# A change to a kernel

A Trainium2 kernel in raw Bass. Each change is traced through the code before it is run; then its result is given, and at the end why.

## The inputs

From the reference program:

~~~python
kernel_name = 'mk_cond_resid_d4_seqx_r4_1ca3c1'
~~~

The reference program's inputs, by name, type and shape:

~~~text
x: float32 [32, 64, 1024]
itok_B_0_15: int32 [32]
itok_B_2_6: int32 [32]
itok_B_78_3631: int32 [32]
itok_B_0_31: int32 [32]
L0_cond_weights: float32 [16, 64, 64]
L1_cond_W_gate: float32 [2752, 1024]
L1_cond_W_up: float32 [2752, 1024]
L1_cond_W_down: float32 [1024, 2752]
L1_cond_A_gate: float32 [1, 16, 16, 1024]
L1_cond_B_gate: float32 [1, 16, 2752, 16]
L1_cond_A_up: float32 [1, 16, 16, 1024]
L1_cond_B_up: float32 [1, 16, 2752, 16]
L1_cond_A_down: float32 [1, 16, 16, 2752]
L1_cond_B_down: float32 [1, 16, 1024, 16]
L2_cond_log_dt: float32 [64]
L2_cond_C: float32 [64, 64, 2]
L2_cond_log_A_real: float32 [64, 64]
L2_cond_A_imag: float32 [64, 64]
L2_cond_D: float32 [64]
L3_cond_weights: float32 [32, 64, 64]
L3_cond_biases: float32 [32, 1, 64]
~~~

## The kernel

This version passes the check below. Parts that the changes do not touch are left out, as marked.

~~~python
from contextlib import ExitStack
import concourse.bass as bass
import numpy as np
from concourse import mybir
ALU = mybir.AluOpType
ACT = mybir.ActivationFunctionType
F32 = mybir.dt.float32
F32R = mybir.dt.float32r
I32 = mybir.dt.int32
P = 128
B, C, T = 32, 64, 1024
F, RANK = 2752, 16
NCOND, NLORA, NSUBJ = 16, 16, 32
NST = 64
NCH = 4
CB = B // NCH
TOK = CB * C
KB = T // P
PAIRS = B // 2
CP = CB // 2
# ... lines 21 to 23 left out
GU = 2 * FULL + 1
D0 = 12
HB = CB // 2
HT = TOK // 2
AD0_U, REST_U, AD1_U, DOWN0A_U, AD2_U, DOWN0B_U = range(2 + 2 * FULL, 8 + 2 * FULL)
AD_UNITS = {AD0_U: (0, 8), AD1_U: (8, 15), AD2_U: (15, FB)}
# ... lines 30 to 32 left out
assert REST * 2 == P and HB * RANK * 2 == P and DOWN1_U % 2 == 0 and TOK == 512
LS = 32
KROW = T + P
TRING, URING = 4, 4
ROUND = 1.5 * 2.0 ** 23
LN2_HI, LN2_LO = 0.693359375, -2.12194440e-4
CONSTS_WBD, CONSTS = 3, 14
# ... lines 40 to 45 stand in the diff
          d_skip, w3, bias, out):
    ctx = ExitStack()
    with ctx:
        def sem(name):
            return ctx.enter_context(nc.semaphore(name))
        def dram(name, shape):
            return nc.dram_tensor(name, shape, F32).ap()
        agu_of = dram("agu_of_batches", (NCH, P, CB * 2 * KB * RANK))
        ad_of = dram("ad_of_batches", (NCH, P, CB, FB * RANK))
        bgu_of = dram("bgu_of_batches", (NCH, HB * RANK, GU + 1, 2, P))
        bd_of = dram("bd_of_batches", (NCH, HB * RANK, KB, 2, P))
        x1_dram = dram("x1_dram", (NCH, P, KB, TOK))
        k_dram = dram("k_dram", (C, KROW))
        base = (nc.sbuf_base + 63) // 64 * 64
        def place(at, items):
            tiles = []
            for name, shape, dt in items:
                tiles.append(nc.alloc_sbuf_tensor_at(name, shape, dt, offset=at))
                at += (int(np.prod(shape[1:])) * 4 + 63) // 64 * 64
            assert at <= nc.sbuf_usable_end, (at, nc.sbuf_usable_end)
            return tiles, at
        (ids, ident, wbd, mask4, len_i, len_f, mask, bcol, ug), at = place(base, [
            ("ids", [1, 4, B], I32), ("ident", [P, P], F32), ("wbd", [P, PAIRS, P], F32),
            ("mask4", [P, HB], F32),
            ("len_i", [P, B], I32), ("len_f", [P, B], F32),
            ("mask", [P, KB, B], F32), ("bcol", [P, PAIRS], F32), ("ug", [P, URING, KB, B], F32)])
        (jj, ph, e_last, dd, kzero), at = place(at, [
            ("jj", [P, LS], F32), ("ph", [P, 1], F32), ("e_last", [LS, 1], F32), ("dd", [LS, C], F32),
            ("kzero", [C, P], F32)])
# ... lines 75 to 78 left out
        (x1out, spare), at = place(x1out_base, [
            ("x1out", [P, 2, TOK], F32), ("spare", [P, KB - 5, TOK], F32)])
        (xlo, xhi), raw_base = place(at, [("xlo", [P, KB, TOK], F32R), ("xhi", [P, KB, TOK], F32R)])
        (x1s,), end = place(stage_base, [("x1s", [P, NCH, KB, TOK], F32)])
# ... lines 83 to 87 left out
        (act_hi, act_lo), at = place(act_base, [
            ("act_hi", [P, FB, TOK], F32R), ("act_lo", [P, FULL, TOK], F32R)])
        small = "aim cre cim adt w1 w2 adt32 wc tmp th s1 c1 sh em er ei n2 qr qi cr ci al be".split()
        (uu, ux, *sm), at = place(act_base + TAIL * TOK * 4, [
            ("uu", [P, C, LS], F32), ("ux", [P, C, LS], F32)] + [("s4_" + n, [P, C], F32) for n in small])
        assert at <= act_base + FB * TOK * 4
        s = dict(zip(small, sm))
        (vv, ue, ex_x, ex_k, ex_r, ex_p, ex_t, ex_i), at = place(act_base + (FB + TAIL) * TOK * 4, [
            ("vv", [P, C, LS], F32), ("ue", [P, C, LS], F32)] + [
            (n, [P, 2, C], I32 if n == "ex_i" else F32) for n in "ex_x ex_k ex_r ex_p ex_t ex_i".split()])
        assert at <= act_base + (FB + FULL) * TOK * 4
# ... lines 99 to 119 stand in the diff
        kp = sem("kernel_step_pe")
        kzero_ready = sem("kzero_ready")
        k_stored = sem("k_stored")
        silu_table = sem("silu_table")
        x_in = [sem(f"x_in{q}") for q in range(CP)]
        l0_done = sem("l0_done")
        l0_hi = sem("l0_hi")
        l0_lo = sem("l0_lo")
# ... lines 128 to 137 left out
        res_step = sem("res_step")
        x1_ready = sem("x1_ready")
        x1_stored = [sem(f"x1_stored{i}") for i in range(2)]
        mask_ready = sem("mask_ready")
        w3_in = sem("w3_in")
        w3_ready = sem("w3_ready")
        x1_in = sem("x1_in")
        toep_in = [sem(f"toep_in{i}") for i in range(TRING)]
        ug_ready = sem("ug_ready")
        toep_ready = sem("toep_ready")
        conv_done = sem("conv_done")
# ... lines 149 to 157 stand in the diff
        def nth(c, u):
            return c * US + (u // 2 + 1)
        xr = x.rearrange("(c q p) t -> c p q t", c=NCH, q=CP)
        outr = out.rearrange("(n p) t -> n p t", p=P)
        def split_views(u):
            i = u % 2
            if u < 2:
                r = raw[:, i, 0:KB, :].rearrange("p a b -> p (a b)").rearrange(
                    "p (b g k r) -> p g b k r", b=HB, g=2, r=RANK)
                v = [t[:, i, 0:KB, :].rearrange("p k (g b r) -> p g b k r", g=2, r=RANK) for t in (whi, wlo)]
                return [(r[:, g], v[0][:, g], v[1][:, g]) for g in range(2)]
            if u in AD_UNITS:
                k0, k1 = AD_UNITS[u]
                n = k1 - k0
# ... lines 172 to 178 left out
        def _(sp):
            def load_x(c):
                for q in range(CP):
                    if not (isinstance(c, int) and c == 0):
                        sp.wait_ge(l0_done, (c - 1) * CP + q + 1)
                    sp.dma_start(xn[:, q, :], xr[c, :, q, :]).then_inc(x_in[q], 16)
            def load_unit(c, u, parts):
                i = u % 2
                sp.wait_ge(lo_done[i], nth(c, u))
                for dst, src in parts:
                    sp.dma_start(dst, src).then_inc(raw_in[i], 16)
            def flat(i, a, b):
                return raw[:, i, :, :].rearrange("p a b -> p (a b)")[:, a:b]
            def load_b(i, k, of, block):
                n = of.shape[1] if block is None else 2
                src = of if block is None else of[:, bass.ds(block, 1), :, :].rearrange("p o f m -> p (o f) m")
                for rows in (slice(0, 64), slice(64, P)):
                    sp.dma_start(raw[rows, i, k:k + n, :], src).then_inc(raw_in[i], 16)
# ... lines 197 to 216 stand in the diff
                        sp.dma_start(raw[:, g, 0:KB, :], wgu[2 * f + g]).then_inc(raw_in[g], 16)
                        load_b(g, KB, bgu_of[c], 2 * f + g)
                def load_a_down(u):
                    k0, k1 = AD_UNITS[u]
                    w = (k1 - k0) * RANK
                    dst = flat(u % 2, 0, CB * w).rearrange("p (b w) -> p b w", w=w)
                    load_unit(c, u, [(dst[:, a:b, :], ad_of[c, :, a:b, k0 * RANK:k1 * RANK])
                                     for a, b in ((0, 3), (3, 6), (6, CB))])
                def load_down_a(i, lb):
                    for k in range(0, D0, D0 // 3):
                        sp.dma_start(raw[:, i, k:k + D0 // 3, :],
                                     wd[lb, :, k:k + D0 // 3, :]).then_inc(raw_in[i], 16)
                def load_down_b(i, lb):
                    sp.dma_start(raw[:, i, 0:FB - D0, :], wd[lb, :, D0:FB, :]).then_inc(raw_in[i], 16)
                    load_b(i, FB - D0, bd_of[c], lb)
                if first:
                    sp.wait_ge(gathered, CB * 2 * 16)
# ... lines 234 to 245 left out
                else:
                    sp.wait_ge(l0_done, NCH * CP)
                    for i in range(2):
                        sp.wait_ge(x1_stored[i], 16 + 16 * (NCH - 1) * KB // 2)
                    sp.dma_start(x1s[:, 0, :, :], x1_dram[0]).then_inc(x1_in, 16)
                def load_down(lb):
                    for i, load in enumerate((load_down_a, load_down_b)):
                        sp.wait_ge(lo_done[i], nth(c, DOWN1_U) + lb - 1)
# ... lines 254 to 258 left out
                for lb in (1, 2):
                    load_down(lb)
                sp.wait_ge(t_ready, 1 + NCH * 5)
                sp.wait_ge(act_done, 1 + NCH * FB)
                sp.dma_start(x1s[:, 1, :, :], x1_dram[1]).then_inc(x1_in, 16)
                with sp.Fori(3, KB) as lb:
                    load_down(lb)
            for row, src in enumerate((cond, lora, subj)):
                sp.dma_start(ids[0:1, row, :], src).then_inc(ids_in, 16)
            load_x(0)
            gather_a_0()
            chunk(0, True, False)
            with sp.Fori(1, NCH - 1) as c:
# ... lines 272 to 278 stand in the diff
                sp.dma_start(rtoep[:, j, :], kt[h]).then_inc(toep_in[j], 16)
            load_x1(0, KB - 2)
            load_x1(KB - 2, KB - 1)
            sp.wait_ge(k_stored, 32)
            for i in range(2):
                sp.wait_ge(lo_done[i], 1 + NCH * US)
# ... lines 285 to 287 left out
            sp.wait_ge(unit_done[1], 1 + NCH * US)
            for j in range(RAW_TILES, TRING):
                load_toep(j, j)
            with sp.Fori(1, C // TRING) as g:
                for j in range(TRING):
# ... lines 293 to 299 stand in the diff
        @block.gpsimd
        def _(pool):
            made = [0]
            def const(ins):
                ins.then_inc(consts, 1)
                made[0] += 1
                pool.wait_ge(consts, made[0])
# ... lines 307 to 309 left out
            const(pool.memset(wbd[:, :, :], 0.0))
            const(pool.memset(ident[:, :], 0.0))
            select(ident[:, :], ALU.not_equal, 1.0, 0, [[-1, P]], 1)
            assert made[0] == CONSTS_WBD
            wv = wbd[:, :, :].rearrange("p n (g d) -> p n g d", g=2)
            def gather_w(n, g, key_row, table, landed):
                k = pool.value_load(ids[0:1, key_row, bass.ds(2 * n + g, 1)], min_val=0,
                                    max_val=table.shape[0] - 1)
                pool.dma_start(wv[64 * g:64 * g + 64, bass.ds(n, 1), g, :],
                               table[bass.ds(k, 1)].rearrange("o c d -> c o d")).then_inc(landed, 16)
                return k
            def add_identity(n0, n1):
                w = wbd[:, n0:n1, :]
                return pool.tensor_tensor(w, w, ident[:, :].unsqueeze(1).to_broadcast([P, n1 - n0, P]), ALU.add)
            def gather_b_gate_up(c, half, b, k, landed):
                pool.dma_start(bgu_of[c, bass.ds(b * RANK, RANK), :, half, :], bgu[k]).then_inc(landed, 16)
            def lora_key(c, half, b):
                return pool.value_load(ids[0:1, 1, bass.ds(c * CB + b + half * HB, 1)], min_val=0,
                                       max_val=NLORA - 1)
            def gather_lora(c, half, b, gate_up, down):
                k = lora_key(c, half, b)
                wa = 2 * KB * RANK
                rows = bass.ds(b * RANK, RANK)
                if gate_up:
                    pool.dma_start(agu_of[c, :, bass.ds((b + half * HB) * wa, wa)],
                                   agu[k]).then_inc(gathered, 16)
                    gather_b_gate_up(c, half, b, k, gathered)
                if down:
                    pool.dma_start(ad_of[c, :, b + half * HB, :], ad[k]).then_inc(gathered, 16)
# ... lines 339 to 359 stand in the diff
            const(pool.memset(ph[C:P, :], 0.0))
            const(pool.memset(e_last[:, :], 0.0))
            select(e_last[:, :], ALU.not_equal, 1.0, 1 - LS, [[0, 1]], 1)
            assert made[0] == CONSTS
            pool.memset(kzero[:, :], 0.0).then_inc(kzero_ready, 1)
# ... lines 365 to 372 stand in the diff
            pool.wait_ge(gathered, CB * 2 * 16)
            pool.wait_ge(kzero_ready, 1)
            pool.dma_start(k_dram[:, T:KROW], kzero[:, :]).then_inc(k_stored, 16)
            pool.wait_ge(kg, KG_K)
            pool.dma_start(k_dram[:, 0:T].rearrange("h (a j) -> a h j", j=LS),
                           ksb[:, :, :]).then_inc(k_stored, 16)
            with pool.Fori(1, NCH) as c:
                for half in range(2):
                    with pool.Fori(0, HB) as b:
                        gather_lora(c, half, b, True, True)
                pool.wait_ge(gathered, (c * CB * 4 + CB * 2) * 16)
            pool.iota(mask[:, :, :], pattern=[[P, KB], [0, B]], base=0, channel_multiplier=1,
                      allow_small_or_imprecise_dtypes=True).then_inc(mask_ready, 1)
            pool.wait_ge(l0_done, NCH * CP)
            with pool.Fori(0, PAIRS) as n:
                for g in range(2):
                    k = gather_w(n, g, 2, w3, w3_in)
                    pool.dma_start(bcol[64 * g:64 * g + 64, bass.ds(n, 1)],
                                   bias[bass.ds(k, 1), :].rearrange("o d -> d o")).then_inc(w3_in, 16)
            pool.wait_ge(w3_in, 2 * 16 * B)
            add_identity(0, PAIRS).then_inc(w3_ready, 1)
            pool.wait_ge(x1_in, 16 * 5)
            pool.wait_ge(x1_ready, CREDIT_X1 + NCH * KB)
            x1h = x1s[:, :, :, :].rearrange("p c l (b h) -> p l c b h", h=C)
            with pool.Fori(0, C // URING) as g:
                for j in range(URING):
# ... lines 399 to 404 stand in the diff
            act.wait_ge(consts, 1)
# ... lines 406 to 425 stand in the diff
                fn(ux[:, :, :], ux[:, :, :], ACT.Sin, TWO_PI)
            def sines_of_step():
                act.wait_ge(kg, KG_TH)
# ... lines 429 to 441 left out
            def hi(c, u):
                i = u % 2
                n = nth(c, u)
                act.wait_ge(raw_in[i], n * 48)
                act.wait_ge(unit_done[i], n)
                for r, w_hi, _ in split_views(u):
                    ins = act.activation(w_hi, r, ACT.Copy)
                ins.then_inc(hi_done[i], 1)
            act.activation(silu[0:1, 0:1], ids[0:1, 0, 0:1].bitcast(F32), ACT.Silu).then_inc(silu_table, 1)
            act.wait_ge(silu_table, 1)
            def chunk(c, first, last):
# ... lines 453 to 464 stand in the diff
                                  x1out[:, 1, :]).then_inc(x1_stored[1], 16)
                def width_block(f, after_gate=None, after_up=None):
                    for g, more in ((0, after_gate), (1, after_up)):
                        act.wait_ge(raw_in[g], (nth(c, 2) + f) * 48)
                        act.wait_ge(unit_done[g], nth(c, 2) + f)
                        act.activation(whi[:, g, 0:KB + 2, :], raw[:, g, 0:KB + 2, :],
                                       ACT.Copy).then_inc(hi_done[g], 1)
# ... lines 472 to 475 left out
                    act.activation(silu[:, :], ps[:, GATE, :], ACT.Silu).then_inc(silu_done, 1)
                if first:
# ... lines 478 to 488 left out
                act.activation(silu[0:REST, :], ps[0:REST, GATE, :], ACT.Silu).then_inc(silu_done, 1)
                hi(c, AD2_U)
                hi(c, DOWN0B_U)
                def store(lb, par):
                    if last:
                        return
                    act.wait_ge(x1_ready, c * KB + lb + (1 + CREDIT_X1))
                    act.dma_start(x1_dram[c, :, lb, :], x1out[:, par, :]).then_inc(x1_stored[par], 16)
                with act.Fori(0, KB // 2 - 1) as h:
                    for par in range(2):
                        for i in range(2):
# ... lines 500 to 502 left out
                            act.activation(whi[:, i, :, :], raw[:, i, :, :], ACT.Copy).then_inc(hi_done[i], 1)
                        store(h * 2 + par, par)
                hi(c, UNITS - 2)
                hi(c, UNITS - 1)
                store(KB - 2, 0)
                if not last:
                    hi(c + 1, 0)
            chunk(0, True, False)
            with act.Fori(1, NCH - 1) as c:
                chunk(c, False, False)
            chunk(NCH - 1, False, True)
            act.wait_ge(unit_done[1], 1 + NCH * US)
            with act.Fori(0, C // TRING) as g:
                for j in range(TRING):
# ... lines 517 to 529 stand in the diff
                for k in range(first, first + nblk):
                    for n, (wt, r) in enumerate(((whi, r_hi), (whi, r_lo), (wlo, r_hi))):
                        ins = pe.matmul(bank, wt[:, w, k, :], r(k), start=start and k == first and n == 0,
                                        stop=stop and k == first + nblk - 1 and n == 2)
                return ins
            def s4d_kernel():
                pe.wait_ge(kg, KG_UV)
                per_bank = 512 // LS
                for h in range(C):
                    hb = h % per_bank
                    ins = pe.matmul(ps[0:LS, 4 + h // per_bank, hb * LS:(hb + 1) * LS], uu[:, h, :],
# ... lines 541 to 552 stand in the diff
                                        wbd[:, bass.ds(c * CP + q, 1), :].rearrange("p o d -> p (o d)"),
                                        start=True, stop=True)
                    ins.then_inc(l0_done, 1)
                pe.wait_ge(x1_ready, c * KB + CREDIT_X1)
                for u in range(2):
                    pe.wait_ge(l0_lo, c * CP + 2 * u + 2)
                    pe.wait_ge(lo_done[u], nth(c, u) + 1)
                    t0 = u * TOK // 2
                    products(ps[:, DOWN + u, 0:TOK // 2], u, KB, lambda k: xhi[:, k, t0:t0 + TOK // 2],
                             lambda k: xlo[:, k, t0:t0 + TOK // 2], True, True).then_inc(unit_done[u], 1)
                def x_hi(k):
                    return xhi[:, k, :]
                def x_lo(k):
                    return xlo[:, k, :]
                def lora_b(bank, w, k, g, stop=True):
                    for half in range(2):
                        for n, wt in enumerate((whi, wlo)):
                            ins = pe.matmul(bank[:, half * HT:half * HT + HT], wt[:, w, k + half, :],
                                            t_hl[:, g, half, :], start=False, stop=stop and half == 1 and n == 1)
                    return ins
                def width_block(f):
# ... lines 574 to 577 left out
                    lora_b(ps[:, GATE, :], 0, KB, 0).then_inc(unit_done[0], 1)
# ... lines 579 to 581 left out
                    lora_b(ps[:, UP, :], 1, KB, 1).then_inc(unit_done[1], 1)
# ... lines 583 to 588 left out
                def a_down(u):
                    k0, k1 = AD_UNITS[u]
                    pe.wait_ge(act_done, c * FB + k1 + 1)
                    pe.wait_ge(lo_done[u % 2], nth(c, u) + 1)
                    for k in range(k0, k1):
                        for half in range(2):
                            w = (whi, wlo)[half][:, u % 2, k - k0, :]
                            cols = slice(half * HT, half * HT + HT)
                            ins = pe.matmul(ps[:, TDB + half, 0:HT], w, act_hi[:, k, cols], start=k == 0,
                                            stop=k == FULL)
                            if k < FULL:
                                ins = pe.matmul(ps[0:P // 2, TDB + half, 0:HT], w[:, 0:P // 2],
                                                act_lo[:, k, cols], start=False, stop=False)
                    ins.then_inc(unit_done[u % 2], 1)
                def rests():
# ... lines 604 to 608 left out
                    lora_b(ps[:, GATE, :], i, KB + 2, 1).then_inc(unit_done[i], 1)
                def down_a(i, par, lb, n):
                    pe.wait_ge(x1_ready, c * KB + lb + (CREDIT_X1 - 1))
# ... lines 612 to 639 left out
            with pe.Fori(0, C // TRING) as g:
                for j in range(TRING):
# ... lines 642 to 645 left out
                    y = ps[:, j % 2, 0:KB * B]
                    u = ug[:, j % URING, :, :].rearrange("p l b -> p (l b)")
                    for d in range(KB):
                        ins = pe.matmul(y[:, d * B:], toep[:, j, d * P:(d + 1) * P], u[:, 0:(KB - d) * B],
                                        start=d == 0, stop=d == KB - 1)
                    ins.then_inc(conv_done, 1)
            pe.wait_ge(x2_done, C + CREDIT_Y)
# ... lines 653 to 674 stand in the diff
                dve.sem_inc(lo_done[i], 1)
                dve.sem_inc(unit_done[i], 1)
                dve.sem_inc(x1_stored[i], 16)
            dve.sem_inc(silu_done, 1)
# ... lines 679 to 682 left out
            dve.sem_inc(x1_ready, CREDIT_X1)
# ... lines 684 to 687 left out
            def did(ins):
                ins.then_inc(kg, 1)
                step[0] += 1
            def after(n=None):
                dve.wait_ge(kg, step[0] if n is None else n)
            def per_h(t):
                return t[:, :].unsqueeze(2).to_broadcast([P, C, LS])
            powers = jj[:, :].unsqueeze(1).to_broadcast([P, C, LS])
# ... lines 696 to 703 stand in the diff
                did(ts(te, ke, ROUND, -ROUND, ALU.add, ALU.add))
                after()
                did(ts(ke, te, -126.0, 127.0, ALU.max, ALU.min))
                after()
                did(stt(re_, ke, -LN2_HI, xe, ALU.mult, ALU.add))
                after()
                did(stt(re_, ke, -LN2_LO, re_, ALU.mult, ALU.add))
                did(ts(te, ke, 127.0, 2.0 ** 23, ALU.add, ALU.mult))
                after()
                did(dve.tensor_copy(ex_i[:, :, :], te))
                did(ts(pe_, re_, 1 / 5040, None, ALU.mult))
# ... lines 715 to 754 left out
            def v_angles():
                did(tt(vv[:, :, :], per_h(s["w1"]), powers, ALU.mult))
                after()
                did(ts(vv[:, :, :], vv[:, :, :], ph[:, 0:1], None, ALU.add))
                after()
                did(ts(ve[:, :, :], vv[:, :, :], ROUND, -ROUND, ALU.add, ALU.add))
                after()
            def v_angles_to_turns_and_u_exponents():
                did(tt(vv[:, :, :], vv[:, :, :], ve[:, :, :], ALU.subtract))
                assert step[0] == KG_V, step
                after()
                did(tt(ue[:, :, :], per_h(s["adt32"]), powers, ALU.mult))
                assert step[0] == KG_UE, step
            def v_exponents():
# ... lines 769 to 775 stand in the diff
                did(tt(a("sh"), a("sh"), a("sh"), ALU.mult))
                did(tt(a("n2"), a("ea"), a("ea"), ALU.mult))
                did(tt(a("cr"), a("aim"), a("aim"), ALU.mult))
                after()
                did(dve.reciprocal(a("tmp"), a("tmp")))
                did(tt(a("n2"), a("n2"), a("cr"), ALU.add))
# ... lines 782 to 786 left out
                did(stt(a("ei"), a("em"), 1.0, a("s1"), ALU.add, ALU.mult))
# ... lines 788 to 835 left out
            def f32(t):
                return t.bitcast(F32)
            def lo(c, u):
                i = u % 2
                dve.wait_ge(hi_done[i], nth(c, u))
                for r, w_hi, w_lo in split_views(u):
                    ins = tt(w_lo, r, f32(w_hi), ALU.subtract)
                ins.then_inc(lo_done[i], 1)
            TS0 = 0
            TSC = 10
            def lora_t_gate_up(c, u):
# ... lines 847 to 849 left out
                tt(t32[:, cols].rearrange("p (b n) -> p b n", n=C),
                   ps[:, DOWN + u, 0:HT].rearrange("p (b n) -> p b n", n=C),
                   mask4[:, :].unsqueeze(2).to_broadcast([P, HB, C]), ALU.mult).then_inc(t_step, 1)
# ... lines 853 to 856 left out
                for g in range(2):
                    mine, other = slice(64 * g, 64 * g + 64), slice(64 - 64 * g, P - 64 * g)
                    dve.wait_ge(t_step, n + 2 + g)
                    tt(t_hl[other, g, u, :], t32[mine, cols], f32(t_hl[mine, g, u, :]),
                       ALU.subtract).then_inc(t_ready, 1)
            def lora_t_down(c):
# ... lines 863 to 866 left out
                dve.tensor_copy(halves, ps[64:P, TDB:TDB + 2, 0:HT]).then_inc(t_step, 1)
                dve.wait_ge(t_step, n + 1)
                tt(halves, halves, ps[0:64, TDB:TDB + 2, 0:HT], ALU.add).then_inc(t_step, 1)
# ... lines 870 to 876 left out
                tt(t_hl[64:P, 0, :, :], halves, f32(t_hl[0:64, 0, :, :]), ALU.subtract).then_inc(t_ready, 1)
            full = slice(0, P)
            def gate_up(c, f, rows, up):
# ... lines 880 to 882 left out
                tt(act32[rows, :], silu[rows, :], up, ALU.mult).then_inc(mul_done, 1)
                dve.wait_ge(mul_done, n + 2)
                if rows == full:
                    a_hi, a_lo = (t[:, bass.ds(f, 1), :].rearrange("p o t -> p (o t)") for t in (act_hi, act_lo))
                else:
                    a_hi, a_lo = act_hi[rows, FULL, :], act_hi[REST:P, FULL, :]
                dve.tensor_copy(a_hi, act32[rows, :]).then_inc(act_hi_done, 1)
                dve.wait_ge(act_hi_done, n + 1)
                tt(a_lo, act32[rows, :], f32(a_hi), ALU.subtract).then_inc(act_done, 1)
# ... lines 892 to 915 stand in the diff
                lo(c, 2)
                for u in range(2):
                    dve.wait_ge(unit_done[u], nth(c, u) + 1)
                    lora_t_gate_up(c, u)
                lo(c, 3)
                if first:
                    step_exponents_and_angles()
                def width_block(f):
                    for g in range(2):
                        dve.wait_ge(hi_done[g], nth(c, 2) + f)
                        tt(wlo[:, g, 0:KB + 2, :], raw[:, g, 0:KB + 2, :], f32(whi[:, g, 0:KB + 2, :]),
                           ALU.subtract).then_inc(lo_done[g], 1)
# ... lines 928 to 939 left out
                with dve.Fori(TAIL + 1 if first else 1, FULL) as f:
                    width_block(f)
                lo(c, AD0_U)
                dve.wait_ge(unit_done[1], nth(c, REST_U - 2) + 1)
                gate_up(c, FULL - 1, full, ps[:, UP, :])
                lo(c, REST_U)
                lo(c, AD1_U)
                lo(c, DOWN0A_U)
                gate_up(c, FULL, slice(0, REST), ps[REST:P, GATE, :])
                lo(c, AD2_U)
                lo(c, DOWN0B_U)
                dve.wait_ge(unit_done[0], nth(c, AD2_U) + 1)
# ... lines 952 to 957 stand in the diff
                        for i in range(2):
                            dve.wait_ge(hi_done[i], nth(c, DOWN1_U) + lb)
                            tt(wlo[:, i, :, :], raw[:, i, :, :], f32(whi[:, i, :, :]),
# ... lines 961 to 968 stand in the diff
                residual(c, KB - 1, 1, last)
            chunk(0, True, False)
            with dve.Fori(1, NCH - 1) as c:
                chunk(c, False, False)
            dve.tensor_copy(len_f[:, :], len_i[:, :]).then_inc(mask_ready, 1)
            dve.wait_ge(mask_ready, 2)
            tt(mask[:, :, :], mask[:, :, :], len_f[:, :].unsqueeze(1).to_broadcast([P, KB, B]),
               ALU.is_lt).then_inc(mask_ready, 1)
            chunk(NCH - 1, False, True)
            dve.wait_ge(mask_ready, 3)
            dve.wait_ge(x1_in, 16 * 5)
            x1h = x1s[:, :, :, :].rearrange("p c l (b h) -> p l c b h", h=C)
            with dve.Fori(0, C // 2) as g:
                for j in range(2):
# ... lines 983 to 985 left out
                    tt(yv[:, j, :, :], ps[:, j, 0:KB * B].rearrange("p (l b) -> p l b", b=B), mask[:, :, :],
                       ALU.mult).then_inc(y_done, 1)
                    dve.wait_ge(y_done, h + (1 + CREDIT_Y))
# ... lines 989 to 1002 stand in the diff
           L2_cond_D, L3_cond_weights, L3_cond_biases):
    import concourse.bacc as bacc
    from concourse.bass_utils import run_bass_kernel_spmd
    n = np.asarray
    cut = FULL * P
    def gate_up_blocks(gate, up, axis_rows):
        g, u = gate[:, :cut].reshape(-1, FULL, P), up[:, :cut].reshape(-1, FULL, P)
        return np.stack([g, u], 2).reshape(-1, 2 * FULL, P)
    wg, wu = n(L1_cond_W_gate).T, n(L1_cond_W_up).T
    w = np.concatenate([gate_up_blocks(wg, wu, T), np.concatenate([wg[:, cut:], wu[:, cut:]], 1)[:, None]], 1)
    wgu = w.reshape(KB, P, GU, P).transpose(2, 1, 0, 3)
    bg = n(L1_cond_B_gate)[0].transpose(0, 2, 1).reshape(NLORA * RANK, F)
    bu = n(L1_cond_B_up)[0].transpose(0, 2, 1).reshape(NLORA * RANK, F)
    zero = np.zeros((NLORA * RANK, REST), np.float32)
    bgu = np.concatenate([gate_up_blocks(bg, bu, 0).reshape(NLORA * RANK, -1), bg[:, cut:], zero, zero,
                          bu[:, cut:]], 1).reshape(NLORA, RANK, GU + 1, P)
    a = np.stack([n(L1_cond_A_gate)[0], n(L1_cond_A_up)[0]], 1)
    agu = a.reshape(NLORA, 2, RANK, KB, P).transpose(0, 4, 1, 3, 2).reshape(NLORA, P, -1)
# ... lines 1021 to 1043 left out
~~~

## The check

Each version is built for the chip and then run in the instruction-level simulator with its race detector on. The run must end, and the outputs must be finite and agree with the reference within bounds. A version can fail by a data race, a semaphore race, a deadlock, NaN or inf, wrong values, a read of memory that it has not written, or a refusal by the build. The simulator fills memory that was never written with NaN and refuses most reads of bytes that still belong to an earlier tile.

## Change 1, to the kernel above

~~~diff
--- before.py
+++ after.py
@@ -40,6 +40,7 @@
 TAIL = FULL // 2 + 1
 KG_TH, KG_U, KG_V, KG_UE, KG_VE = 23, 32, 36, 37, 38
 KG_UV, KG_K = 73, 75
+SP_BGU = 2
 KA_ALL = 9
 TWO_PI = 6.283185
 def build(nc, x, cond, lora, length, subj, w0, wgu, wd, agu, ad, bgu, bd, log_dt, c_ri, log_ar, a_im,
@@ -99,21 +100,22 @@
         s |= {"dt_": ex_x[:, 0, :], "ea": ex_x[:, 1, :]}
         (ve,), _ = place(x1out_base, [("ve", [P, C, LS], F32)])
         (ksb,), _ = place(x1out_base, [("ksb", [LS, C, LS], F32)])
-        (rtoep, toep, yv, x2n, ostage), _ = place(raw_base, [
+        (rtoep, toep, yv, x2hi, x2lo, ostage, w3hi, w3lo), _ = place(raw_base, [
             ("rtoep", [P, TRING, T], F32), ("toep", [P, TRING, T], F32), ("yv", [P, 2, KB, B], F32),
-            ("x2n", [P, 2, T], F32), ("ostage", [P, 2, T], F32)])
+            ("x2hi", [P, 2, T], F32R), ("x2lo", [P, 2, T], F32R), ("ostage", [P, 2, T], F32),
+            ("w3hi", [P, PAIRS, P], F32R), ("w3lo", [P, PAIRS, P], F32R)])
         RAW_TILES = 2 * 12 * P // T
         ps = ctx.enter_context(nc.psum_tensor("ps", [P, 8, 512], F32))
-        GATE, UP, DOWN, TDB, L0B = 0, 1, 2, 6, 4
+        GATE, UP, DOWN, TDB = 0, 1, 2, 6
+        L0_BANKS = (4, 6, 0, 4)
         ids_in = sem("ids_in")
         par_in = sem("par_in")
         consts = sem("consts")
-        w0_first_in = sem("w0_first_in")
+        w0_first_in = [sem(f"w0_first_in{g}") for g in range(2)]
         w0_in = sem("w0_in")
-        c_in = sem("c_in")
-        w0_ready = sem("w0_ready")
-        agu_in = sem("agu_in")
-        bgu_in = sem("bgu_in")
+        w0_ready = [sem(f"w0_ready{i}") for i in range(2)]
+        agu_in = [sem(f"agu_in{i}") for i in range(2)]
+        bgu_in = [sem(f"bgu_in{i}") for i in range(2)]
         gathered = sem("gathered")
         kg = sem("kernel_step")
         ka = sem("kernel_step_act")
@@ -149,9 +151,12 @@
         y_done = sem("y_done")
         x2_done = sem("x2_done")
         turned = sem("turned")
-        x2n_ready = sem("x2n_ready")
+        w3_hi = sem("w3_hi")
+        w3_lo = sem("w3_lo")
+        x2_hi = sem("x2_hi")
+        x2_lo = sem("x2_lo")
         l3_done = sem("l3_done")
-        out_ready = sem("out_ready")
+        out_ready = [sem(f"out_ready{i}") for i in range(2)]
         out_stored = [sem(f"out_stored{i}") for i in range(2)]
         CREDIT_CONV, CREDIT_Y, CREDIT_X1 = TRING, 2, 2
         block = ctx.enter_context(nc.Block())
@@ -197,20 +202,28 @@
             def gather_a_0():
                 sp.wait_ge(ids_in, 48)
                 wa = 2 * KB * RANK
-                for b in range(CB):
+                for b in range(HB):
                     k = sp.value_load(ids[0:1, 1, b:b + 1], min_val=0, max_val=NLORA - 1)
-                    sp.dma_start(agu_of[0, :, b * wa:(b + 1) * wa], agu[k]).then_inc(agu_in, 16)
+                    sp.dma_start(agu_of[0, :, b * wa:(b + 1) * wa], agu[k]).then_inc(agu_in[0], 16)
+            def gather_b_0():
+                for b in range(CB - SP_BGU, CB):
+                    k = sp.value_load(ids[0:1, 1, b:b + 1], min_val=0, max_val=NLORA - 1)
+                    rows = slice(b % HB * RANK, b % HB * RANK + RANK)
+                    sp.dma_start(bgu_of[0, rows, :, b // HB, :], bgu[k]).then_inc(bgu_in[1], 16)
             def chunk(c, first, last):
-                if first:
-                    sp.wait_ge(agu_in, CB * 16)
-                else:
+                if not first:
                     sp.wait_ge(gathered, (c * CB * 4 + CB * 2) * 16)
                 n = HB * 2 * KB * RANK
                 for u in range(2):
+                    if first and u == 1:
+                        gather_b_0()
+                    if first:
+                        sp.wait_ge(agu_in[u], HB * 16)
                     load_unit(c, u, [(flat(u, a, b), agu_of[c, :, u * n + a:u * n + b])
                                      for a, b in ((0, n // 2), (n // 2, 3 * n // 4), (3 * n // 4, n))])
                 if first:
-                    sp.wait_ge(bgu_in, CB * 16)
+                    sp.wait_ge(bgu_in[0], (CB - SP_BGU) * 16)
+                    sp.wait_ge(bgu_in[1], SP_BGU * 16)
                 with sp.Fori(0, FULL) as f:
                     for g in range(2):
                         sp.wait_ge(lo_done[g], nth(c, 2) + f)
@@ -272,7 +285,7 @@
                 chunk(c, False, False)
             chunk(NCH - 1, False, True)
             def load_x1(k0, k1):
-                sp.wait_ge(x1_ready, CREDIT_X1 + (NCH - 1) * KB + k1)
+                sp.wait_ge(res_step, (NCH - 1) * KB + k1)
                 sp.dma_start(x1s[:, 2, k0:k1, :], x1_dram[2, :, k0:k1, :]).then_inc(x1_in, 16)
             kt = bass.AP(k_dram.tensor, 0, [[KROW, C], [1, P], [1, T]])
             def load_toep(h, j):
@@ -293,7 +306,8 @@
                     sp.wait_ge(toep_ready, g * TRING + (j + 1))
                     load_toep(g * TRING + j, j)
             for n in range(PAIRS):
-                sp.wait_ge(out_ready, n + 1)
+                for i in range(2):
+                    sp.wait_ge(out_ready[i], n + 1)
                 sp.dma_start(outr[n], ostage[:, n % 2, :]).then_inc(out_stored[n % 2], 16)
             for i in range(2):
                 sp.wait_ge(out_stored[i], 16 * PAIRS // 2)
@@ -339,21 +353,25 @@
                     pool.dma_start(bd_of[c, rows, :, half, :], bd[k]).then_inc(gathered, 16)
             pool.wait_ge(ids_in, 48)
             with pool.Fori(0, CP) as n:
-                gather_w(n, 0, 0, w0, w0_in)
+                gather_w(n, 0, 0, w0, w0_first_in[0])
             for m in (mask4[0:64, :], mask4[64:P, :]):
                 const(pool.memset(m, 0.5))
                 select(m, ALU.is_ge, 0.0, 0, [[-RANK, HB]], 1)
                 select(m, ALU.is_ge, 0.0, RANK - 1, [[RANK, HB]], -1)
-            pool.wait_ge(w0_in, 16 * CP)
-            pool.wait_ge(w0_first_in, 16 * CP)
-            add_identity(0, CP).then_inc(w0_ready, 1)
             for half in range(2):
-                with pool.Fori(0, HB) as b:
-                    gather_b_gate_up(0, half, b, lora_key(0, half, b), bgu_in)
+                with pool.Fori(0, HB - half * SP_BGU) as b:
+                    gather_b_gate_up(0, half, b, lora_key(0, half, b), bgu_in[0])
+            def load(dst, src):
+                pool.dma_start(dst, src).then_inc(par_in, 16)
+            load(ex_x[:, 0, :], log_dt.partition_broadcast(P))
             for g in range(2):
                 rows = slice(64 * g, 64 * g + 64)
-                pool.dma_start(s["cre"][rows, :], c_ri[0]).then_inc(c_in, 16)
-                pool.dma_start(s["cim"][rows, :], c_ri[1]).then_inc(c_in, 16)
+                load(ex_x[rows, 1, :], log_ar)
+                load(s["aim"][rows, :], a_im)
+                load(s["cre"][rows, :], c_ri[0])
+                load(s["cim"][rows, :], c_ri[1])
+            load(dd[:, :], d_skip.partition_broadcast(LS))
+            load(len_i[:, :], length.partition_broadcast(P))
             const(pool.iota(jj[:, :], pattern=[[-1, LS]], base=LS - 1, channel_multiplier=0,
                             allow_small_or_imprecise_dtypes=True))
             const(pool.memset(ph[0:C, :], 0.25))
@@ -365,8 +383,8 @@
             with pool.Fori(CP, PAIRS) as n:
                 for g in range(2):
                     gather_w(n, g, 0, w0, w0_in)
-            pool.wait_ge(w0_in, 16 * (B - CP))
-            add_identity(CP, PAIRS).then_inc(w0_ready, 1)
+            pool.wait_ge(w0_in, 16 * (B - CB))
+            add_identity(CP, PAIRS).then_inc(w0_ready[1], 1)
             for half in range(2):
                 with pool.Fori(0, HB) as b:
                     gather_lora(0, half, b, False, True)
@@ -399,6 +417,9 @@
                     pool.wait_ge(conv_done, g * URING + (j + 1 - URING + CREDIT_CONV))
                     pool.tensor_copy(ug[:, j, :, :].rearrange("p l (c b) -> p l c b", c=NCH),
                                      x1h[:, :, :, :, g * URING + j]).then_inc(ug_ready, 1)
+            pool.wait_ge(w3_hi, 1)
+            pool.tensor_tensor(w3lo[:, :, :], wbd[:, :, :], w3hi[:, :, :].bitcast(F32),
+                               ALU.subtract).then_inc(w3_lo, 1)
         @block.scalar
         def _(act):
             act.wait_ge(ids_in, 48)
@@ -406,20 +427,15 @@
             for b in range(1, CB, 2):
                 k = act.value_load(ids[0:1, 0, b:b + 1], min_val=0, max_val=NCOND - 1)
                 act.dma_start(wbd[C:P, b // 2, C:P],
-                              w0[bass.ds(k, 1)].rearrange("o c d -> c (o d)")).then_inc(w0_first_in, 16)
-            def load(dst, src):
-                act.dma_start(dst, src).then_inc(par_in, 16)
-            load(ex_x[:, 0, :], log_dt.partition_broadcast(P))
-            for g in range(2):
-                rows = slice(64 * g, 64 * g + 64)
-                load(ex_x[rows, 1, :], log_ar)
-                load(s["aim"][rows, :], a_im)
-            load(dd[:, :], d_skip.partition_broadcast(LS))
-            load(len_i[:, :], length.partition_broadcast(P))
+                              w0[bass.ds(k, 1)].rearrange("o c d -> c (o d)")).then_inc(w0_first_in[1], 16)
+            wa = 2 * KB * RANK
+            for b in range(HB, CB):
+                k = act.value_load(ids[0:1, 1, b:b + 1], min_val=0, max_val=NLORA - 1)
+                act.dma_start(agu_of[0, :, b * wa:(b + 1) * wa], agu[k]).then_inc(agu_in[1], 16)
             def fn(dst, src, f, scale=1.0):
                 act.activation(dst, src, f, scale=scale).then_inc(ka, 1)
             def sine_u():
-                act.wait_ge(par_in, 7 * 16)
+                act.wait_ge(par_in, 11 * 16)
                 act.wait_ge(kg, KG_U)
                 fn(uu[:, :, :], uu[:, :, :], ACT.Sin, TWO_PI)
             def sine_u_quarter():
@@ -453,12 +469,12 @@
                 act.wait_ge(x1_ready, c * KB + CREDIT_X1)
                 for q in range(CP):
                     act.wait_ge(l0_done, c * CP + q + 1)
-                    b = L0B + 2 * (q % 2)
+                    b = L0_BANKS[q]
                     act.activation(xhi[:, :, q * P:(q + 1) * P],
                                    ps[:, b:b + 2, :].rearrange("p b (k m) -> p (b k) m", m=P),
                                    ACT.Copy).then_inc(l0_hi, 1)
-                if first:
-                    hi(c, 0)
+                    if first and q == 1:
+                        hi(c, 0)
                 hi(c, 1)
                 if not first:
                     act.dma_start(x1_dram[bass.ds(c - 1, 1), :, KB - 1, :].rearrange("o p t -> (o p) t"),
@@ -517,13 +533,25 @@
                     act.wait_ge(toep_in[j], g * 16 + 16)
                     act.wait_ge(conv_done, g * TRING + (j + 1))
                     act.activation(toep[:, j, :], rtoep[:, j, ::-1], ACT.Copy).then_inc(toep_ready, 1)
-            for n in range(PAIRS):
+            act.wait_ge(w3_ready, 1)
+            act.activation(w3hi[:, :, :], wbd[:, :, :], ACT.Copy).then_inc(w3_hi, 1)
+            def x2_hi_part(n):
                 act.wait_ge(turned, n + 1)
                 if n >= 2:
                     act.wait_ge(l3_done, n - 1)
                 b = 2 * (n % 2)
-                act.activation(x2n[:, n % 2, :], ps[:, b:b + 2, :].rearrange("p a t -> p (a t)"),
-                               ACT.Copy).then_inc(x2n_ready, 1)
+                act.activation(x2hi[:, n % 2, :], ps[:, b:b + 2, :].rearrange("p a t -> p (a t)"),
+                               ACT.Copy).then_inc(x2_hi, 1)
+            x2_hi_part(0)
+            x2_hi_part(1)
+            for n in range(PAIRS):
+                act.wait_ge(l3_done, n + 1)
+                if n >= 2:
+                    act.wait_ge(out_stored[n % 2], 16 * (n // 2))
+                act.activation(ostage[:, n % 2, T // 2:T], ps[:, 5 + 2 * (n % 2), :], ACT.Identity,
+                               bias=bcol[:, n:n + 1]).then_inc(out_ready[1], 1)
+                if n + 2 < PAIRS:
+                    x2_hi_part(n + 2)
         @block.tensor
         def _(pe):
             def products(bank, w, nblk, r_hi, r_lo, start, stop, first=0):
@@ -541,12 +569,12 @@
                                     vv[:, h, :], start=True, stop=True)
                 ins.then_inc(kp, 1)
             def chunk(c, first):
-                pe.wait_ge(w0_ready, 1 if first else 2)
+                pe.wait_ge(w0_ready[0 if first else 1], 1)
                 for q in range(CP):
                     pe.wait_ge(x_in[q], c * 16 + 16)
-                    if q >= 2:
-                        pe.wait_ge(l0_lo, c * CP + q - 1)
-                    b = L0B + 2 * (q % 2)
+                    if q == 3:
+                        pe.wait_ge(l0_lo, c * CP + 1)
+                    b = L0_BANKS[q]
                     for k in range(KB):
                         ins = pe.matmul(ps[:, b + k // 4, (k % 4) * P:(k % 4) * P + P],
                                         xn[:, q, k * P:(k + 1) * P],
@@ -653,22 +681,27 @@
             pe.wait_ge(w3_ready, 1)
             def turn(n):
                 if n >= 2:
-                    pe.wait_ge(x2n_ready, n - 1)
+                    pe.wait_ge(x2_lo, n - 1)
                 for k in range(KB):
                     ins = pe.transpose(ps[:, 2 * (n % 2) + k // 4, (k % 4) * P:(k % 4) * P + P],
                                        x1s[:, n // CP, k, (n % CP) * P:(n % CP) * P + P], ident[:, :])
                 ins.then_inc(turned, 1)
             turn(0)
+            turn(1)
             for n in range(PAIRS):
-                if n + 1 < PAIRS:
-                    turn(n + 1)
-                pe.wait_ge(x2n_ready, n + 1)
+                pe.wait_ge(x2_lo, n + 1)
+                if n == 0:
+                    pe.wait_ge(w3_lo, 1)
                 if n >= 2:
-                    pe.wait_ge(out_ready, n - 1)
+                    for i in range(2):
+                        pe.wait_ge(out_ready[i], n - 1)
                 for k in range(2):
-                    ins = pe.matmul(ps[:, 4 + 2 * (n % 2) + k, :], wbd[:, n, :],
-                                    x2n[:, n % 2, k * 512:(k + 1) * 512], start=True, stop=True)
+                    for m, (w, x2) in enumerate(((w3hi, x2hi), (w3hi, x2lo), (w3lo, x2hi))):
+                        ins = pe.matmul(ps[:, 4 + 2 * (n % 2) + k, :], w[:, n, :],
+                                        x2[:, n % 2, k * 512:(k + 1) * 512], start=m == 0, stop=m == 2)
                 ins.then_inc(l3_done, 1)
+                if n + 2 < PAIRS:
+                    turn(n + 2)
         @block.vector
         def _(dve):
             for i in range(2):
@@ -696,8 +729,13 @@
             tt, ts, stt = dve.tensor_tensor, dve.tensor_scalar, dve.scalar_tensor_tensor
             def a(n):
                 return s[n][:, :]
+            dve.wait_ge(consts, CONSTS_WBD)
+            for g in range(2):
+                dve.wait_ge(w0_first_in[g], 16 * CP)
+            tt(wbd[:, 0:CP, :], wbd[:, 0:CP, :], ident[:, :].unsqueeze(1).to_broadcast([P, CP, P]),
+               ALU.add).then_inc(w0_ready[0], 1)
             def step_exponents_and_angles():
-                dve.wait_ge(par_in, 7 * 16)
+                dve.wait_ge(par_in, 11 * 16)
                 xe, ke, re_, pe_, te = (t[:, :, :] for t in (ex_x, ex_k, ex_r, ex_p, ex_t))
                 did(ts(ke, xe, float(1 / np.log(2)), None, ALU.mult))
                 after()
@@ -769,7 +807,6 @@
                 did(tt(ve[:, :, :], per_h(s["adt"]), powers, ALU.mult))
                 assert step[0] == KG_VE, step
             def coefficients():
-                dve.wait_ge(c_in, 64)
                 dve.wait_ge(ka, KA_ALL)
                 after()
                 did(ts(a("tmp"), a("th"), -1.0, 1.0, ALU.mult, ALU.add))
@@ -892,24 +929,29 @@
             def residual(c, lb, par, last):
                 dve.wait_ge(unit_done[1], nth(c, DOWN0B_U) + lb + 1)
                 if last:
+                    dve.wait_ge(res_step, c * KB + lb + 1)
                     o = x1s[:, NCH - 1, bass.ds(lb, 1), :].rearrange("p o t -> p (o t)")
-                else:
-                    dve.wait_ge(x1_stored[par], c * (KB // 2 * 16) + (lb - par) * 8 + 16)
-                    o = x1out[:, par, :]
+                    tt(o, ps[:, DOWN + par, :], o, ALU.add).then_inc(x1_ready, 1)
+                    return
+                dve.wait_ge(x1_stored[par], c * (KB // 2 * 16) + (lb - par) * 8 + 16)
+                o = x1out[:, par, :]
                 tt(o, ps[:, DOWN + par, :], f32(xhi[:, bass.ds(lb, 1), :]).rearrange("p o t -> p (o t)"),
                    ALU.add).then_inc(res_step, 1)
                 dve.wait_ge(res_step, c * KB + lb + 1)
                 tt(o, o, f32(xlo[:, bass.ds(lb, 1), :]).rearrange("p o t -> p (o t)"),
                    ALU.add).then_inc(x1_ready, 1)
+            def fold_x0(lb):
+                tt(x1s[:, NCH - 1, bass.ds(lb, 1), :], f32(xhi[:, bass.ds(lb, 1), :]),
+                   f32(xlo[:, bass.ds(lb, 1), :]), ALU.add).then_inc(res_step, 1)
             def chunk(c, first, last):
                 for q in range(CP):
                     dve.wait_ge(l0_hi, c * CP + q + 1)
-                    b = L0B + 2 * (q % 2)
+                    b = L0_BANKS[q]
                     sl = slice(q * P, (q + 1) * P)
                     tt(xlo[:, :, sl], ps[:, b:b + 2, :].rearrange("p b (k m) -> p (b k) m", m=P),
                        f32(xhi[:, :, sl]), ALU.subtract).then_inc(l0_lo, 1)
-                if first:
-                    lo(c, 0)
+                    if first and q == 1:
+                        lo(c, 0)
                 lo(c, 1)
                 if first:
                     dve.wait_ge(consts, CONSTS)
@@ -952,6 +994,8 @@
                 lora_t_down(c)
                 if first:
                     dve.wait_ge(k_stored, 32)
+                if last:
+                    fold_x0(0)
                 with dve.Fori(0, KB // 2 - 1) as h:
                     for par in range(2):
                         lb = h * 2 + par
@@ -961,8 +1005,12 @@
                                ALU.subtract).then_inc(lo_done[i], 1)
                             if i == 0:
                                 residual(c, lb, par, last)
+                                if last:
+                                    fold_x0(lb + 1)
                 lo(c, UNITS - 2)
                 residual(c, KB - 2, 0, last)
+                if last:
+                    fold_x0(KB - 1)
                 lo(c, UNITS - 1)
                 if not last:
                     lo(c + 1, 0)
@@ -989,14 +1037,23 @@
                     xh = x1h[:, :, :, :, h]
                     tt(xh, xh, yv[:, j, :, :].rearrange("p l (c b) -> p l c b", c=NCH),
                        ALU.add).then_inc(x2_done, 1)
+            def x2_lo_part(n):
+                dve.wait_ge(x2_hi, n + 1)
+                if n >= 2:
+                    dve.wait_ge(l3_done, n - 1)
+                b = 2 * (n % 2)
+                tt(x2lo[:, n % 2, :], ps[:, b:b + 2, :].rearrange("p a t -> p (a t)"),
+                   f32(x2hi[:, n % 2, :]), ALU.subtract).then_inc(x2_lo, 1)
+            x2_lo_part(0)
+            x2_lo_part(1)
             for n in range(PAIRS):
                 dve.wait_ge(l3_done, n + 1)
                 if n >= 2:
                     dve.wait_ge(out_stored[n % 2], 16 * (n // 2))
-                ts(ostage[:, n % 2, :], ps[:, 4 + 2 * (n % 2):6 + 2 * (n % 2), :].rearrange("p a t -> p (a t)"),
-                   bcol[:, n:n + 1], None, ALU.add).then_inc(out_ready, 1)
-def blocks(a, n):
-    return a.reshape(n, P, -1).transpose(1, 0, 2)
+                ts(ostage[:, n % 2, 0:T // 2], ps[:, 4 + 2 * (n % 2), :], bcol[:, n:n + 1], None,
+                   ALU.add).then_inc(out_ready[0], 1)
+                if n + 2 < PAIRS:
+                    x2_lo_part(n + 2)
 def kernel(x, itok_B_0_15, itok_B_2_6, itok_B_78_3631, itok_B_0_31, L0_cond_weights, L1_cond_W_gate,
            L1_cond_W_up, L1_cond_W_down, L1_cond_A_gate, L1_cond_B_gate, L1_cond_A_up, L1_cond_B_up,
            L1_cond_A_down, L1_cond_B_down, L2_cond_log_dt, L2_cond_C, L2_cond_log_A_real, L2_cond_A_imag,
~~~

### Trace

1. The diff, hunk by hunk.
- Constants: `SP_BGU = 2`.
- Tail tiles at `raw_base`: `x2n` becomes `x2hi`, `x2lo`; `w3hi`, `w3lo` are added. `L0_BANKS = (4, 6, 0, 4)` replaces `L0B`. `w0_first_in`, `w0_ready`, `agu_in`, `bgu_in`, `out_ready` become pairs; `c_in` goes; `w3_hi`, `w3_lo`, `x2_hi`, `x2_lo` arrive.
- SP: gathers half of `agu` and two `bgu` batches; `load_x1` waits on `res_step`; the output waits on both `out_ready`.
- Pool: all `par_in` loads, six `bgu` gathers, no first identity add, a final `w3lo`.
- ACT: the other `agu` half, earlier `hi(c, 0)`, `w3hi`, `x2_hi_part`, half of the output.
- PE: layer 0 banks, waits, three-product layer 3, turn order.
- DVE: first identity add, `fold_x0`, shorter last residual, `x2_lo_part`, half of the output. `def blocks` goes.

2. Gather counts. B=32, NCH=4 give CB=8, HB=4, CP=4, PAIRS=16. SP loads b=0..3, 64 on `agu_in[0]`; ACT b=4..7, 64 on `agu_in[1]`. Unit u reads columns u*1024 to (u+1)*1024, with wa=256, so exactly b=4u..4u+3. The wait `HB * 16` is 64, the full total. For `bgu`, Pool runs b=0..3 in half 0 and b=0,1 in half 1, giving 96 = (8-2)*16. SP takes b=6,7: rows 32:48 and 48:64, half 1, total 32. All eight slots are covered once. ACT has `act.wait_ge(ids_in, 48)` before its `value_load`. Closed.

3. Layer 0 weights. Are both halves landed before DVE adds the identity? Pool's four g=0 DMAs give 64 and ACT's b=1,3,5,7 give 64; DVE waits each at `16 * CP` = 64. `consts` >= 3 covers the zeroing and `ident`. PE waits `w0_ready[0]`. The remaining Pool gathers are 12*2=24 DMAs, and the wait is `16 * (B - CB)` = 384 = 24*16. Later chunks wait `w0_ready[1]`, incremented by Pool alone. The w3 gathers overwrite wbd only after `l0_done` reaches 16, which follows both adds. Both DVE inputs start at partition 0, so the quadrant hazard does not arise.

4. Parameters. Pool issues 1 + 2*4 + 2 = 11 loads, and both waiters use `11 * 16`. DVE has waited for all of them in `step_exponents_and_angles`, so removing `c_in` loses nothing for `cre` and `cim`. `len_i` is read later on DVE. Pool's constants remain 3+6+1+2+2=14. Closed.

5. Layer 0 banks: q=0 uses 4,5; q=1 uses 6,7; q=2 uses 0,1; q=3 uses 4,5 again. For q=3 the wait `l0_lo >= c*CP + 1` follows DVE's read of q=0, which follows ACT's read. Could q=2 in chunk 1 hit GATE or UP still being read? PE passed `pe.wait_ge(act_done, c * FB + k1 + 1)` for AD2 with k1=FB, so all gate and up reads of chunk 0 are done. Could width block 0 overwrite q=2's banks? Before products u=1, PE waits `l0_lo >= c*CP+4`. Closed. The s4d matmuls use banks 4 to 7 after that same wait.

6. Early `hi(0, 0)`. ACT handles q=0, q=1, then waits 48 on `raw_in[0]`; SP supplies it from `agu_in[0]` and the credit on `lo_done[0]`. DVE does q=0, q=1, then `lo(0,0)`. PE q=3 needs only l0_lo=1. No cycle. Products u=0 need l0_lo=2 and lo_done[0]=2, both met before q=2 is handled on DVE.

7. Fold. In chunks 0 to 2 each residual increments `res_step` once, total 24. In chunk 3, fold(0) makes 25 and residual(0) waits 25. In the loop lb=0..5 the folds are 1..6; residual(6) waits 31; fold(7) makes 32; residual(7) waits 32. The count matches at each trip. PE no longer needs `xhi`: DVE passed `unit_done[0]` for AD2, and PE completes matmuls in program order, as the Trainium skill's TensorE page states.

8. Does `load_x1` come too early? It writes `x1s[:, 2, k0:k1]` once fold k1-1 is done; the waits of the printed calls are 24+6=30 and 24+7=31. The last-chunk residual now touches only PSUM and `x1s[:, 3]`, so no read of `xlo` below k1 remains. The old waits by block index fit slot 2 lying block for block on `xlo`. The line giving `stage_base` is left out. Chunk 2 in DRAM is stored by then: SP earlier waited both `x1_stored` at 16+16*12=208. With slot 3 on `xhi`, the fold is exactly in place. If slot 3 were elsewhere, the old code wrote the same block at nearly the same point. Pool's readers still wait all 32 on `x1_ready`. DOWN bank reuse still follows `x1_ready`, now set by the instruction that reads the bank.

9. Tail memory: 4096+4096+512+5*2048 = 18944 words, 75776 bytes. `place` asserts the end. The tiles from raw to act_lo add up to 36864+4096+45056+43008=129024 bytes if they follow on directly, so the growth falls inside dead act tiles. ACT writes `w3hi` after `unit_done[1] >= 1 + NCH*US`, past the last PE reader. `w3lo` follows `w3_hi`, and `x2lo` follows `x2_hi`, both downstream of that wait.

10. Layer 3, n=0. Turns 0 and 1 fill banks 0,1 and 2,3. ACT writes x2hi[0]; DVE waits x2_hi=1 and writes x2lo[0]. PE waits x2_lo=1 and w3_lo=1, then fills banks 4 and 5 with three products each, start on m=0 and stop on m=2. One group is open per bank. Both operands are F32R. Turn 2 waits x2_lo >= 1, so banks 0,1 have been read by both engines.

11. Middle trip n=6. PE waits `out_ready` 5 on both, so banks 4,5 of n=4 are drained. ACT reads bank 5 and DVE bank 4: different banks, no collision. Both waited out_stored[0] = 48, three stores (n=0,2,4). ACT then does part 8: turned 9 comes from PE's turn 8 right after matmul 6. The overwrite of x2hi[0] follows l3_done 7, after DVE's part 6 and matmul 6. DVE part 8 likewise. No cycle: turn 8 needs only x2_lo 7. Last trip n=15 turns nothing; SP waits 16 on each `out_ready` and finally 128 on each `out_stored`.

12. Bias: `bcol` is complete at `w3_ready`, which ACT waits on directly and DVE through `l3_done`. `ACT.Identity` takes a [P,1] bias. Is Pool legal for `w3lo`? Its operands `wbd`, `w3hi`, `w3lo` are all SBUF; the Trainium skill does not say how Pool writes F32R, but a low part loses little either way. Dropping the low-by-low product costs little precision.

13. Removed names. `blocks` and `L0B` have no use in printed lines; lines 1021 to 1043 of the host part are left out, so `blocks` cannot be checked there.

14. Weighing. No certain fault is found. The riskiest new access is SP's load over `xlo` released by `res_step`; it is closed by `tt(x1s[:, NCH - 1, ...` in `fold_x0` being the last reader of that block. Residual doubts are the unseen layout and Pool's F32R output. The forecast is a pass.

Verdict before the run: it passes the check (chance of passing: 85 in 100).

### Result

The version passed the check.

## Why change 1 passed

A near version failed with a semaphore race:

~~~text
SemaphoreRace: Pool (I-977) increments semaphore 104:w0_in from 64 to 80 and is not ordered after DVE (I-3963)'s wait for it >= 64, which can be met by Pool (I-840) (incremented it to 16), Pool (I-840) (incremented it to 32), Pool (I-840) (incremented it to 48), Pool (I-840) (incremented it to 64) and also by Pool (I-840) (incremented it to 32), Pool (I-840) (incremented it to 48), Pool (I-840) (incremented it to 64) and this update: on hardware the wait may pass after either.
~~~

From that version to this one (the hunks that bear on the fault; 7 others are left out):

~~~diff
--- before.py
+++ after.py
@@ -106,13 +107,14 @@
         RAW_TILES = 2 * 12 * P // T
         ps = ctx.enter_context(nc.psum_tensor("ps", [P, 8, 512], F32))
-        GATE, UP, DOWN, TDB, L0B = 0, 1, 2, 6, 4
+        GATE, UP, DOWN, TDB = 0, 1, 2, 6
+        L0_BANKS = (4, 6, 0, 4)
         ids_in = sem("ids_in")
         par_in = sem("par_in")
         consts = sem("consts")
-        w0_first_in = sem("w0_first_in")
+        w0_first_in = [sem(f"w0_first_in{g}") for g in range(2)]
         w0_in = sem("w0_in")
-        w0_ready = sem("w0_ready")
+        w0_ready = [sem(f"w0_ready{i}") for i in range(2)]
         agu_in = [sem(f"agu_in{i}") for i in range(2)]
-        bgu_in = sem("bgu_in")
+        bgu_in = [sem(f"bgu_in{i}") for i in range(2)]
         gathered = sem("gathered")
         kg = sem("kernel_step")
@@ -344,5 +354,5 @@
             pool.wait_ge(ids_in, 48)
             with pool.Fori(0, CP) as n:
-                gather_w(n, 0, 0, w0, w0_in)
+                gather_w(n, 0, 0, w0, w0_first_in[0])
             for m in (mask4[0:64, :], mask4[64:P, :]):
                 const(pool.memset(m, 0.5))
@@ -374,6 +384,6 @@
                 for g in range(2):
                     gather_w(n, g, 0, w0, w0_in)
-            pool.wait_ge(w0_in, 16 * (B - CP))
-            add_identity(CP, PAIRS).then_inc(w0_ready, 1)
+            pool.wait_ge(w0_in, 16 * (B - CB))
+            add_identity(CP, PAIRS).then_inc(w0_ready[1], 1)
             for half in range(2):
                 with pool.Fori(0, HB) as b:
@@ -418,5 +428,5 @@
                 k = act.value_load(ids[0:1, 0, b:b + 1], min_val=0, max_val=NCOND - 1)
                 act.dma_start(wbd[C:P, b // 2, C:P],
-                              w0[bass.ds(k, 1)].rearrange("o c d -> c (o d)")).then_inc(w0_first_in, 16)
+                              w0[bass.ds(k, 1)].rearrange("o c d -> c (o d)")).then_inc(w0_first_in[1], 16)
             wa = 2 * KB * RANK
             for b in range(HB, CB):
@@ -560,10 +570,10 @@
                 ins.then_inc(kp, 1)
             def chunk(c, first):
-                pe.wait_ge(w0_ready, 1 if first else 2)
+                pe.wait_ge(w0_ready[0 if first else 1], 1)
                 for q in range(CP):
                     pe.wait_ge(x_in[q], c * 16 + 16)
-                    if q >= 2:
-                        pe.wait_ge(l0_lo, c * CP + q - 1)
-                    b = L0B + 2 * (q % 2)
+                    if q == 3:
+                        pe.wait_ge(l0_lo, c * CP + 1)
+                    b = L0_BANKS[q]
                     for k in range(KB):
                         ins = pe.matmul(ps[:, b + k // 4, (k % 4) * P:(k % 4) * P + P],
@@ -721,8 +731,8 @@
                 return s[n][:, :]
             dve.wait_ge(consts, CONSTS_WBD)
-            dve.wait_ge(w0_in, 16 * CP)
-            dve.wait_ge(w0_first_in, 16 * CP)
+            for g in range(2):
+                dve.wait_ge(w0_first_in[g], 16 * CP)
             tt(wbd[:, 0:CP, :], wbd[:, 0:CP, :], ident[:, :].unsqueeze(1).to_broadcast([P, CP, P]),
-               ALU.add).then_inc(w0_ready, 1)
+               ALU.add).then_inc(w0_ready[0], 1)
             def step_exponents_and_angles():
                 dve.wait_ge(par_in, 11 * 16)
~~~

The place that could most easily break is the identity add on pairs 0 to 3, moved from Pool to DVE. Pool issues four gathers for it, then, without waiting for DVE, 24 more in `with pool.Fori(CP, PAIRS) as n:`.

The near version put both sets on `w0_in`, and DVE waited `dve.wait_ge(w0_in, 16 * CP)`, 64. The message says that I-977's increment from 64 to 80 is not ordered after this wait, and that the wait can be met by I-840's increments or partly by that one. I-840 is likely the first gather loop and I-977 the later one.

The passing version sends the first set to `w0_first_in[0]`, whose total is 64, and ACT's four DMAs to `w0_first_in[1]`. `w0_in` keeps 24 increments, and Pool waits `16 * (B - CB)` = 384. In the kernel before the change, `pool.wait_ge(w0_in, 16 * CP)` stood on Pool before the later gathers were issued.

The rule is in the message: a wait must not be reachable through an unordered later increment. The Trainium skill's DMA page gives the chip's reason: with DMAs in flight on one semaphore, a later one's early engine completions fill the count. DVE could then add to weights not yet landed (not run).

`w0_ready` is split likewise, since DVE now makes one increment and Pool the other; the message does not name it.

The trace in hindsight. The forecast was right. Step 3 decided it: it counted 64 on each `w0_first_in` semaphore, 384 on `w0_in`, and saw `w0_ready[1]` "incremented by Pool alone". It did not say that sharing `w0_in` would race with Pool's later gathers, and step 14 named the load over `xlo` as the riskiest access instead. Steps 7, 8 and 11 recount correctly: `res_step` 25, 31 and 32, the printed loads at 30 and 31, stores at 48 and 128. Steps 8 and 9 rested on left-out placement lines, and steps 12 and 13 left Pool's F32R output and `blocks` open; the pass settles these for the build and the simulator only.

To carry over. When a wait on a DMA semaphore moves from the engine that issues the DMAs to another engine, check whether the issuer goes on incrementing that semaphore without being ordered after the moved wait or after the increments that it counts. If it does, order those later increments after one of the two, or give the awaited group a semaphore whose full total is the awaited value.
